# A change to a kernel

A Trainium2 kernel in raw Bass. Each change is traced through the code before it is run; then its result is given, and at the end why.

## The inputs

From the reference program:

~~~python
kernel_name = 'mk_early_fusion_d1_tok_img1024_r4_a06761'
~~~

The reference program's inputs, by name, type and shape:

~~~text
x: float32 [16, 3, 96, 96]
txt: float32 [16, 77, 256]
L0_tok_ln1_g: float32 [768]
L0_tok_ln1_b: float32 [768]
L0_tok_W_proj: float32 [768, 256]
L0_tok_b_proj: float32 [256]
L0_tok_ln2_g: float32 [256]
L0_tok_ln2_b: float32 [256]
L0_tok_cls_token: float32 [1, 1, 256]
L0_tok_pos_emb: float32 [1, 37, 256]
L0_attn_w_attn: float32 [768, 256]
L0_attn_w_proj: float32 [256, 256]
L0_ffn_gate_w: float32 [256, 8]
L0_ffn_w1: float32 [8, 256, 1024]
L0_ffn_b1: float32 [8, 1024]
L0_ffn_w2: float32 [8, 1024, 256]
L0_ffn_b2: float32 [8, 256]
~~~

## The kernel

This version passes the check below. Parts that the changes do not touch are left out, as marked.

~~~python
from contextlib import ExitStack
import concourse.bass as bass
from concourse import mybir
ALU = mybir.AluOpType
ACT = mybir.ActivationFunctionType
AX = mybir.AxisListType
F32 = mybir.dt.float32
BF16 = mybir.dt.bfloat16
F32R = mybir.dt.float32r
I32 = mybir.dt.int32
U32 = mybir.dt.uint32
LN_EPS = 1e-5
MASKED = -1e30
def loop_by(unroll, eng, count, step):
    rest = count % unroll
    for n in range(unroll + rest):
        step(n, n % unroll)
    with eng.Fori(1, count // unroll) as i:
        for n in range(rest, rest + unroll):
            step(unroll * i + n, n % unroll)
def fusion_program(nc, x, txt, ln1_g, ln1_b, w_patch, b_patch, ln2_g, ln2_b, cls_token, pos_emb,
                   w_attn, w_proj, gate_w, w1, b1, w2, b2, out):
    B, C, HH, _ = x.shape
    S, E = txt.shape[1:]
    PS = 16
    G = HH // PS
    T = 1 + G * G + S
    R = B * G
    PD = C * PS * PS
    PC = PD // 128
    EC = E // 128
    H, DK = 16, E // 16
    X, _, F = w1.shape
    FC = F // 128
    SLOT = 128
    NBLK = (B * T + X * (SLOT - 1)) // SLOT
    NBLK += NBLK % 2
    NFULL = -(-B * T // SLOT)
    RES = E
    NOBODY = 1 << 20
    FIRST = 13
    SECOND = B - FIRST
    EARLY = -(-(FIRST * T - X * (SLOT - 1)) // SLOT)
    LATE = NBLK - EARLY
    FULLS = FIRST * T // SLOT
    AWAY = 32 * SLOT
    RING = 4
    WHOLE = 2
    PIECES = 3
    HG = 4
    NG = H // HG
    PAIRS = 4
    OWN_MASKS = 2
    HALF = B // 2
    TILES = G
    WP = G // 2
    PROJ, LOGITS = EC * T, 2 * EC * T
    RANKS = EC * T
    TELLS = RANKS + (SECOND + 1) * X
    assert EARLY == RING and LATE >= (B * T - EARLY * SLOT + X * (SLOT - 1)) // SLOT
    assert EARLY + LATE <= AWAY // SLOT and FIRST + 1 >= B - 2
    token_rows = nc.dram_tensor("token_rows", [B * T, 2 * E], F32)
    out_rows = out.rearrange("b t d -> (b t) d")
    with ExitStack() as ctx:
        def sb(name, shape, dt=F32):
            return ctx.enter_context(nc.sbuf_tensor(name, shape, dt))
        def sem(name):
            return ctx.enter_context(nc.semaphore(name))
# ... lines 69 to 76 left out
        def carver(room):
            taken = [0]
            def carve(width):
                taken[0] += width
                assert taken[0] <= room.shape[1]
                return room[:, taken[0] - width:taken[0]]
            return carve
# ... lines 84 to 102 left out
        WORK = 5120
# ... lines 104 to 109 left out
        k_pair = carve(2 * EC * T).rearrange("p (c v t) -> p c v t", c=EC, v=2)
# ... lines 111 to 136 left out
        before = sb("before", [T, T], BF16)
        ones_bf = sb("ones_bf", [T, T], BF16)
        head_of = sb("head_of", [128, H // EC])
        in_pair = sb("in_pair", [128, 2])
        ones_pair = sb("ones_pair", [T, 2, 2 * DK])
        minus_half = sb("minus_half", [128, B])
# ... lines 143 to 200 left out
        bank = [ctx.enter_context(nc.psum_tensor(f"bank{i}", [128, 512], F32)) for i in range(8)]
# ... lines 202 to 235 left out
        pz_done = sem("pz_done")
        px_pool = sem("px_pool")
        pz_pool = sem("pz_pool")
        p_chain = sem("p_chain")
        pz_chain = sem("pz_chain")
        posb_done = sem("posb_done")
        wT_ps = sem("wT_ps")
        wT_copied = sem("wT_copied")
        ln1_chain = sem("ln1_chain")
        ln1_stats = sem("ln1_stats")
        ln1_pool = sem("ln1_pool")
        xn_scaled = sem("xn_scaled")
        xn_ready = sem("xn_ready")
        xnT_ps = sem("xnT_ps")
        xnT_copied = sem("xnT_copied")
        qk_ps = sem("qk_ps")
        q_copied = sem("q_copied")
        k_copied = sem("k_copied")
        v_ps = sem("v_ps")
        v_copied = sem("v_copied")
        scores_ps = sem("scores_ps")
        max_done = sem("max_done")
        shifted = sem("shifted")
        exp_done = sem("exp_done")
        pT_ps = sem("pT_ps")
        pT_copied = sem("pT_copied")
        pT2_copied = sem("pT2_copied")
        sums_ps = sem("sums_ps")
        masked = sem("masked")
        pv_ps = sem("pv_ps")
        rsum_done = sem("rsum_done")
        o_done = sem("o_done")
        proj_ps = sem("proj_ps")
        resid_done = sem("resid_done")
        ln2_chain = sem("ln2_chain")
        ln2_stats = sem("ln2_stats")
        ln2_pool = sem("ln2_pool")
# ... lines 273 to 305 left out
        PEELED = 4
        LN1_GROUPS = [range(0, 1), range(1, 2), range(2, 4)]
        LN1_AHEAD, LN1_TAIL = 4, len(LN1_GROUPS) - 4
        LN1_PLACES = [range(2, 3), range(3, 4), range(0, 2)]
        PATCH_LOADS = 16 * (PC // C)
        Z_LOADS = 16 * (3 + 2 * WP)
        ROW_LOADS = 16 * 2 * WP
        def attention_steps(eng, step):
            for s in range(PEELED):
                step(s, s % 2)
            with eng.Fori(PEELED // 2, (B - LN1_AHEAD) // 2) as i:
                step(2 * i, 0)
                step(2 * i + 1, 1)
            for s in range(B - LN1_AHEAD, B + 1):
                step(s, s % 2)
        def product_bank(t):
            return 4 + t % 2
        def patch_bank(w):
            return 6 if w == G - 1 else 2 * (w % 2)
        def entry(n):
            return n if not isinstance(n, int) or 0 <= n < B else None
        def early(index, least):
            return isinstance(index, int) and index < least
        block = ctx.enter_context(nc.Block())
        @block.sync
# ... lines 331 to 352 left out
            def place_tile(t):
                a, u = t // WP, t % WP
                sp.wait_ge(pz_done, t + 1)
                for v in range(2):
                    w = 1 + 2 * u + v
                    sp.dma_start(rows[w:w + G * (G - 1) + 1:G, a * HALF:(a + 1) * HALF, :],
                                 pz[v * half:(v + 1) * half, t, :]).then_inc(ld_rows[a], 16)
# ... lines 360 to 369 left out
            def keep(b, par):
                sp.wait_ge(x2n_ready, b + 1)
                sp.dma_start(token_rows[bass.ds(b * T, T), :], x2[:, par, :]).then_inc(st_x2[par], 16)
            def load_w1(k):
                e = sp.value_load(blk_ex[0:1, k:k + 1], min_val=0, max_val=X - 1)
                if k >= RING:
                    sp.wait_ge(hid_ps, 2 * (k - RING + 1))
                sp.dma_start(w1_now[:, k % RING], w1[bass.ds(e, 1)].rearrange("e (k p) f -> p (e k) f", p=128))\
                    .then_inc(ld_w1[k % RING], 16)
# ... lines 379 to 394 left out
        def _(pool):
# ... lines 396 to 434 left out
            def rstd(mv, rs, chain, base):
                n, m, _ = mv.shape
                pool.tensor_tensor(rs[:, :, 1], mv[:, :, 1], eps[0:n, 0:m], ALU.add).then_inc(chain, 1)
                pool.wait_ge(chain, base + 1)
                return pool.tensor_tensor(rs[:, :, 0], rs[:, :, 1], minus_half[0:n, 0:m], ALU.pow)
            def patch_rstd(w):
                pool.wait_ge(px_stats, w + 1)
                rstd(pmv[:, w:w + 1, :], prs[:, w:w + 1, :], px_pool, w).then_inc(px_rstd, 1)
            def tile_rstd(t):
                pool.wait_ge(pz_stats, t + 1)
                rstd(zmv[:, t:t + 1, :], zrs[:, t:t + 1, :], pz_pool, t).then_inc(pz_rstd, 1)
            def add_ln2_b(u):
                pool.tensor_tensor(pos_bc[:, u, :], pos_bc[:, u, :], ln2_b_bc, ALU.add).then_inc(posb_done, 1)
# ... lines 448 to 459 left out
            def ln1_rstd(n, places):
                g = slice(places.start, places.stop)
                pool.wait_ge(ln1_stats, n + 1)
                rstd(mv1[:, g, :], rs1[:, g, :], ln1_pool, 2 * n).then_inc(ln1_pool, 1)
                pool.wait_ge(ln1_pool, 2 * n + 2)
            def normalise(n, par):
                pool.tensor_tensor(xn[:, par, :], rows[:, n, :],
                                   mv1[:, par, 0:1].to_broadcast([T, E]), ALU.subtract).then_inc(xn_scaled, 1)
                pool.wait_ge(xn_scaled, n - 1)
                pool.tensor_tensor(xn[:, par, :], xn[:, par, :],
                                   rs1[:, par, 0:1].to_broadcast([T, E]), ALU.mult).then_inc(xn_ready, 1)
            ln1_rstd(0, LN1_PLACES[0])
            ln1_rstd(1, LN1_PLACES[1])
# ... lines 473 to 477 left out
            def load_block(k):
                if k >= RING:
                    pool.wait_ge(blk_done, k - RING + 1)
                known = B if k >= EARLY else FIRST
                pool.indirect_dma_start(
                    out=blk_in[:, k % RING, :], out_offset=None, in_=token_rows[0:known * T, :],
                    in_offset=bass.IndirectOffsetOnAxis(ap=from_row[:, k:k + 1].bitcast(U32), axis=0))\
                    .then_inc(ld_blk[k % RING], 16)
            def store_block(k):
                pool.wait_ge(blk_done, k + 1)
                pool.indirect_dma_start(
                    out=out_rows, out_offset=bass.IndirectOffsetOnAxis(ap=to_row[:, k:k + 1].bitcast(U32), axis=0),
                    in_=blk_out[:, k % 2, :], in_offset=None,
                    bounds_check=last_row, oob_is_err=False).then_inc(st_out[k % 2], 16)
            def attention(s, par):
                ahead, b, coming = entry(s + 2), entry(s - 1), entry(s + LN1_AHEAD)
                if ahead is not None:
                    pool.wait_ge(xnT_ps, s + 1)
                    normalise(ahead, par)
                if isinstance(s, int) and s == B:
                    for image in range(2):
                        pool.wait_ge(st_x2[image], 16 * ((FIRST + 1 - image) // 2))
                    pool.wait_ge(from_row_done, 1)
                    load_block(0)
                    load_block(1)
                if b is not None:
                    pool.wait_ge(ln2_stats, b + 1)
                    rstd(mv2[:, 1 - par:2 - par, :], rs2[:, 1 - par:2 - par, :], ln2_pool, b).then_inc(ln2_rstd, 1)
                if coming is not None:
                    ln1_rstd(coming + LN1_TAIL, range(par, par + 1))
            attention_steps(pool, attention)
            load_block(2)
# ... lines 510 to 525 left out
        def _(act):
# ... lines 527 to 535 left out
            def patch_evict(w):
                first = patch_bank(w)
                act.wait_ge(px_T, w + 1)
                for c in range(PC):
                    src = bank[first + c // 3][:, (c % 3) * R:(c % 3 + 1) * R]
                    ins = act.activation(pxT[:, c, w // 2, :, w % 2, :].rearrange("p a (h b) -> p a h b", h=G),
                                         src.rearrange("p (a b h) -> p a h b", a=2, h=G),
                                         ACT.Identity, bias=pg[:, c // 2, 1, c % 2:c % 2 + 1],
                                         scale=pg[:, c // 2, 0, c % 2:c % 2 + 1])
                ins.then_inc(px_Tcopied, 1)
            for w in range(G - 1):
                patch_evict(w)
            def keep_wT(g):
                act.wait_ge(wT_ps, g + 1)
                dst = w_attnT[:, :, g * 256:(g + 1) * 256] if g < 3 else w_projT[:, :, :]
                act.activation(dst, bank[6 + g % 2][:, :].rearrange("p (k n) -> p k n", k=EC), ACT.Copy)\
                   .then_inc(wT_copied, 1)
# ... lines 553 to 561 left out
            A, V, OX = bank[0], bank[1], bank[7]
            def copy_xnT(n, par):
                act.wait_ge(xnT_ps, n + 1)
                if not early(n, 2):
                    act.wait_ge(v_ps, n - 1)
                act.activation(xnT[:, par, :, :], V[:, E:E + EC * T].rearrange("p (k t) -> p k t", k=EC),
                               ACT.Copy).then_inc(xnT_copied, 1)
            def write_mask(g):
                act.activation(bank[2 + g][0:T, 0:HG * T], mask_f[:, :, :].rearrange("p h t -> p (h t)"),
                               ACT.Copy).then_inc(masked, 1)
            def copy_q(n):
                act.wait_ge(qk_ps, n + 1)
                if not early(n, 1):
                    act.wait_ge(scores_ps, NG * n)
                act.activation(q_sb, A[:, 0:EC * T].rearrange("p (c t) -> p c t", c=EC), ACT.Copy,
                               scale=float(DK) ** -0.5)\
                   .then_inc(q_copied, 1)
            def copy_k(n, v):
                act.activation(k_pair[:, :, v, :], A[:, EC * T:2 * EC * T].rearrange("p (c t) -> p c t", c=EC),
                               ACT.Identity, scale=in_pair[:, v:v + 1]).then_inc(k_copied, 1)
            def copy_v(n, par, more=True):
                act.wait_ge(v_ps, n + 1)
                if more:
                    act.wait_ge(xnT_ps, n + 2)
                if not early(n, 2):
                    act.wait_ge(pv_ps, n - 1)
                act.activation(v_pad[:, par, :, 0:4:3, :],
                               V[0:T, 0:E].rearrange("p (g v d) -> p g v d", g=H // 2, v=2), ACT.Copy)\
                   .then_inc(v_copied, 1)
            copy_xnT(0, 0)
            copy_q(0)
            copy_k(0, 0)
            copy_k(0, 1)
            copy_xnT(1, 1)
            copy_v(0, 0)
            def copy_x2T(r):
                act.wait_ge(x2T_ps, r + 1)
                if not early(r, 1):
                    act.wait_ge(logit_ps, r)
                act.activation(x2T[:, :, :], OX[:, 0:EC * T].rearrange("p (k t) -> p k t", k=EC),
                               ACT.Copy).then_inc(x2T_copied, 1)
            def keep_ranks():
                act.wait_ge(early_ranks_ps, 1)
                act.activation(count1[:, :], A[0:T, FIRST * X:(FIRST + 1) * X], ACT.Copy).then_inc(ranks_kept, 1)
                act.activation(ranks[:, 0:FIRST, :], A[0:T, 0:FIRST * X].rearrange("p (b x) -> p b x", x=X),
                               ACT.Copy).then_inc(ranks_kept, 1)
            def exp_logits(n, first, last):
                act.wait_ge(l_shifted, n + 1)
                act.activation(lexp[:, first:last, :], lexp[:, first:last, :], ACT.Exp).then_inc(l_exp, 1)
            def attention(s, par):
                f, n, m, r = entry(s), entry(s + 1), entry(s + 2), entry(s - 2)
                def copy_pT(g, copied=pT_copied):
                    act.wait_ge(pT_ps, NG * f + g + 1)
                    if g == 0 and not early(f, 1):
                        act.wait_ge(pv_ps, f)
                    act.activation(probsT[:, g, :, :, :],
                                   bank[2 + g][0:T, 0:HG * T].rearrange("p (c v t) -> p c v t", c=EC, v=2),
                                   ACT.Copy).then_inc(copied, 1)
                def exponentiate_scores():
                    act.wait_ge(max_done, NG * f + 1)
                    if not early(f, 1):
                        act.wait_ge(pT_ps, NG * (f - 1) + 1)
                    for h in range(HG):
                        ins = act.activation(probs[:, 0, h, :], bank[2][0:T, h * T:(h + 1) * T], ACT.Exp,
                                             bias=smax[:, 0, h:h + 1])
                    ins.then_inc(exp_done, 1)
                def exponentiate(g):
                    act.wait_ge(shifted, (NG - 1) * f + g)
                    act.activation(probs[:, g, :, :], probs[:, g, :, :], ACT.Exp).then_inc(exp_done, 1)
                if r is not None:
                    copy_x2T(r)
                if isinstance(s, int) and s == FIRST + 2:
                    exp_logits(0, 0, FIRST)
                    keep_ranks()
                if f is not None:
                    exponentiate_scores()
                    if n is not None:
                        copy_q(n)
                    exponentiate(1)
                    copy_pT(0)
                    exponentiate(2)
                    exponentiate(3)
                    copy_pT(1)
                    if n is None:
                        copy_pT(2, pT2_copied)
                    copy_pT(3)
                if n is not None:
                    act.wait_ge(pT2_copied, f + 1)
                    act.wait_ge(pT_copied, 3 * f + 3)
                    for g in range(NG - OWN_MASKS, NG):
                        write_mask(g)
                    copy_k(n, 0)
                    copy_k(n, 1)
                    copy_v(n, 1 - par, more=m is not None)
                if m is not None:
                    copy_xnT(m, par)
            attention_steps(act, attention)
            act.activation(unused[:, :], ones_f[0:1, 0:1], ACT.Gelu)
            act.wait_ge(blk_ex_done, 1)
            def upper_w2(k, e):
                for c in range(0, FC, FC // 2):
                    part = slice(c, c + FC // 2)
                    act.activation(w2_up[:, part, :], w2_sb[:, bass.ds(e, 1), part, :], ACT.Copy)\
                       .then_inc(w2_upper, 1)
            def expert(k, par, split=True):
                e = act.value_load(blk_ex[0:1, bass.ds(k, 1)], min_val=0, max_val=X - 1)
                for c in range(FC):
                    if c % 4 == 0:
                        act.wait_ge(hid_ps, 2 * k + c // 4 + 1)
                        if not early(k, 2):
                            act.wait_ge(y_ps, k - 1)
# ... lines 673 to 696 left out
        def _(pe):
            pe.wait_ge(pool_const, 7)
            def keep_awake(times, idle=bank[6]):
                for n in range(times):
                    pe.matmul(idle[0:T, 0:HG * T], ident_bf[:, :], mask_bf[:, :, :].rearrange("p h t -> p (h t)"),
                              start=True, stop=True)
            def patch_T(w):
                first = patch_bank(w)
                pe.wait_ge(px_norm, w + 1)
                if 2 <= w < G - 1:
                    pe.wait_ge(px_Tcopied, w - 1)
                for c in range(PC):
                    ins = pe.transpose(bank[first + c // 3][:, (c % 3) * R:(c % 3 + 1) * R],
                                       pxn[:, w % 4, c * 128:(c + 1) * 128], ident[0:R, 0:R])
                ins.then_inc(px_T, 1)
# ... lines 712 to 724 left out
            def weight_T(g):
                if g == 0:
                    pe.wait_ge(ld_nat, 32)
                if g >= 2:
                    pe.wait_ge(wT_copied, g - 1)
                for k in range(EC):
                    for i in range(2):
                        ins = pe.transpose(bank[6 + g % 2][:, k * 256 + i * 128:k * 256 + (i + 1) * 128],
                                           w_nat[:, 2 * g + i, k * 128:(k + 1) * 128], ident[:, :])
                ins.then_inc(wT_ps, 1)
# ... lines 735 to 766 left out
            A, V, O, OX = bank[0], bank[1], bank[6], bank[7]
            def norm_T(n, par):
                pe.wait_ge(xn_ready, n + 1)
                for k in range(EC):
                    ins = pe.transpose(V[:, E + k * T:E + (k + 1) * T], xn[:, par, k * 128:(k + 1) * 128],
                                       ident[0:T, 0:T])
                ins.then_inc(xnT_ps, 1)
            def project_qk(n, par):
                pe.wait_ge(xnT_copied, n + 1)
                for m in range(2 * EC):
                    for k in range(EC):
                        ins = pe.matmul(A[:, m * T:(m + 1) * T], w_attnT[:, k, m * 128:(m + 1) * 128],
                                        xnT[:, par, k, :], start=(k == 0), stop=(k == EC - 1))
                ins.then_inc(qk_ps, 1)
            def project_v(n, par):
                for k in range(EC):
                    ins = pe.matmul(V[0:T, 0:E], xnT[:, par, k, :], w_attnT[:, k, 2 * E:3 * E],
                                    start=(k == 0), stop=(k == EC - 1))
                ins.then_inc(v_ps, 1)
            def mask(g):
                pe.matmul(bank[2 + g][0:T, 0:HG * T], ident_bf[:, :],
                          mask_bf[:, :, :].rearrange("p h t -> p (h t)"), start=True, stop=False)
            picks = chosen_bf[:, :, :].rearrange("p b x -> p (b x)")
            def early_ranks():
                pe.wait_ge(chosen_done, 1)
                pe.matmul(A[0:T, 0:(FIRST + 1) * X], before[:, :], picks[:, 0:(FIRST + 1) * X], start=True, stop=False)
                for d in range(1, FIRST + 1):
                    ins = pe.matmul(A[0:T, d * X:(FIRST + 1) * X], ones_bf[:, :], picks[:, 0:(FIRST + 1 - d) * X],
                                    start=False, stop=(d == FIRST))
                ins.then_inc(early_ranks_ps, 1)
            def late_ranks():
                width = (SECOND + 1) * X
                pe.wait_ge(chosen_done, 2)
                pe.matmul(OX[0:T, RANKS:RANKS + width], before[:, :], picks[:, FIRST * X:], start=True, stop=False)
                for d in range(1, SECOND + 1):
                    ins = pe.matmul(OX[0:T, RANKS + d * X:RANKS + width], ones_bf[:, :],
                                    picks[:, FIRST * X:(B + 1 - d) * X], start=False, stop=(d == SECOND))
                ins.then_inc(rank_ps, 1)
            def tell(out, tagged, images, first, last):
                for b in range(images):
                    ins = pe.matmul(out, in_slot[:, b, :], tagged[:, b, first:last, :].rearrange("p f k -> p (f k)"),
                                    start=(b == 0), stop=(b == images - 1))
                return ins
            def normed_T(r, par):
                pe.wait_ge(x2n_ready, r + 1)
                for k in range(EC):
                    ins = pe.transpose(OX[:, k * T:(k + 1) * T], x2[:, par, k * 128:(k + 1) * 128],
                                       ident[0:T, 0:T])
                ins.then_inc(x2T_ps, 1)
            def find_logits(r):
                pe.wait_ge(x2T_copied, r + 1)
                for k in range(EC):
                    ins = pe.matmul(OX[0:T, LOGITS:LOGITS + X], x2T[:, k, :], gate_sb[:, k, :],
                                    start=(k == 0), stop=(k == EC - 1))
                ins.then_inc(logit_ps, 1)
# ... lines 822 to 831 left out
            def attention(s, par):
                f, n, m, b, r = entry(s), entry(s + 1), entry(s + 2), entry(s - 1), entry(s - 2)
                def probs_T(g):
                    pe.wait_ge(exp_done, NG * f + g + 1)
                    for i in range(HG):
                        ins = pe.matmul(bank[2 + g][0:T, i * T:(i + 1) * T], probs[:, g, i, :], ident[0:T, 0:T],
                                        start=(i == 0), stop=(i == HG - 1), is_transpose=True)
                    ins.then_inc(pT_ps, 1)
                def probs_copied(g):
                    if g == 2:
                        pe.wait_ge(pT2_copied, f + 1)
                    else:
                        pe.wait_ge(pT_copied, 3 * f + min(g, 2) + 1)
                def next_mask(g):
                    probs_copied(g)
                    mask(g)
                if f is not None:
                    pe.wait_ge(q_copied, f + 1)
                    pe.wait_ge(k_copied, 2 * f + 2)
                    if not early(f, 1):
                        pe.wait_ge(masked, OWN_MASKS * f + 1)
                    for c in range(EC):
                        for j in range(PAIRS):
                            rows_j = slice(32 * j, 32 * j + 32)
                            ins = pe.matmul(bank[2 + j][0:T, c * 2 * T:(c + 1) * 2 * T], q_sb[rows_j, c, :],
                                            k_pair[rows_j, c, :, :].rearrange("p v t -> p (v t)"), start=False,
                                            stop=(c == EC - 1), skip_group_check=not early(f, 1) and j >= NG - OWN_MASKS)
                            if c == EC - 1:
                                ins.then_inc(scores_ps, 1)
                if early(s, 1):
                    pe.wait_ge(xnT_copied, 2)
                    project_v(0, 0)
                if r is not None:
                    if b is not None:
                        pe.wait_ge(rsum_done, b + 1)
                    normed_T(r, par)
                if isinstance(s, int) and s == FIRST + 2:
                    early_ranks()
                if n is not None:
# ... lines 871 to 892 left out
                if f is not None:
# ... lines 894 to 915 left out
                    for c in range(EC):
                        for v in range(2):
                            for j in range(PAIRS):
                                out = O[32 * j:32 * j + 32, c * T:(c + 1) * T]
                                ins = pe.matmul(out, v_pad[:, par, PAIRS * c + j, 2 * v:2 * v + 2, :]
                                                .rearrange("p u d -> p (u d)"), probsT[:, j, c, v, :],
                                                start=(c == 0 and v == 0), stop=(v == 1), skip_group_check=True)
                    ins.then_inc(pv_ps, 1)
            attention_steps(pe, attention)
            def block_T(k, slot):
                pe.wait_ge(ld_blk[slot], 16 // RING * (k - slot) + 16)
                if early(k, 1):
                    pe.wait_ge(resid_done, B)
                else:
                    pe.wait_ge(blkT_copied, k)
                for c in range(EC):
                    ins = pe.transpose(bank[6][:, c * 128:(c + 1) * 128],
                                       blk_in[:, slot, c * 128:(c + 1) * 128], ident[:, :])
                ins.then_inc(blkT_ps, 1)
# ... lines 935 to 948 left out
            def down(k, par, halves=range(2)):
                if halves[0] == 0:
                    pe.wait_ge(act_split, k - WHOLE + 1)
                    pe.wait_ge(blk_done, k - 1)
                for c in range(halves[0] * FC // 2, (halves[-1] + 1) * FC // 2):
                    if c % (FC // 2) == 0:
                        pe.wait_ge(w2_split, 2 * (k - WHOLE) + c // (FC // 2) + 1)
                    for n, (a, w) in enumerate(((act_up, w2_up), (act_up, w2_low), (act_low, w2_up))):
                        ins = pe.matmul(bank[4 + par][:, 0:E], a[:, c, :], w[:, c, :],
                                        start=(c == 0 and n == 0), stop=(c == FC - 1 and n == 2))
                if c == FC - 1:
                    ins.then_inc(y_ps, 1)
            def whole_expert(k):
                return pe.value_load(blk_ex[0:1, k:k + 1], min_val=0, max_val=X - 1)
            def down_whole(k, par, e, half):
                if half == 0 and not early(k, 2):
                    pe.wait_ge(blk_done, k - 1)
                pe.wait_ge(gelu_done, 2 * k + half + 1)
                for c in range(half * FC // 2, (half + 1) * FC // 2):
                    ins = pe.matmul(bank[4 + par][:, 0:E], actT[:, par, c, :], w2_sb[:, bass.ds(e, 1), c, :],
                                    start=(c == 0), stop=(c == FC - 1))
                if half:
                    ins.then_inc(y_ps, 1)
            def turn(k, slot, more=True):
                par = slot % 2
                hidden(k + 1, (slot + 1) % RING)
                if more:
                    block_T(k + 2, (slot + 2) % RING)
                down(k, par)
# ... lines 978 to 1024 left out
        def _(dve):
            patches = px.rearrange("r c (p w q) -> r c w p q", p=PS, w=G)
            def patch_stats(w):
                for c in range(C):
                    if w == 0:
                        dve.wait_ge(ld_x[c], 16)
                    ins = dve.bn_stats(px_six[:, w, c, :], patches[:, c, w])
                ins.then_inc(p_chain, 1)
                dve.wait_ge(p_chain, w + 1)
                dve.bn_aggr(pmv[:, w, :], px_six[:, w, :, :]).then_inc(px_stats, 1)
            def patch_norm(w):
                dve.wait_ge(px_rstd, w + 1)
                if w >= 4:
                    dve.wait_ge(px_T, w - 3)
                dve.tensor_scalar(pxn[:, w % 4, :].rearrange("r (c p q) -> r c p q", c=C, p=PS),
                                  patches[:, :, w], pmv[:, w, 0:1], prs[:, w, 0:1],
                                  ALU.subtract, ALU.mult).then_inc(px_norm, 1)
            def last_evict():
                w = G - 1
                first = patch_bank(w)
                dve.wait_ge(px_T, w + 1)
                for c in range(PC):
                    src = bank[first + c // 3][:, (c % 3) * R:(c % 3 + 1) * R]
                    ins = dve.tensor_scalar(pxT[:, c, w // 2, :, w % 2, :].rearrange("p a (h b) -> p a h b", h=G),
                                            src.rearrange("p (a b h) -> p a h b", a=2, h=G),
                                            pg[:, c // 2, 0, c % 2:c % 2 + 1], pg[:, c // 2, 1, c % 2:c % 2 + 1],
                                            ALU.mult, ALU.add)
                ins.then_inc(last_Tcopied, 1)
            def tile_stats(t):
                z = pz[:, t, :]
                dve.wait_ge(pz_ps, t + 1)
                dve.tensor_tensor(z, bank[product_bank(t)][0:R, 0:E], b_patch_bc, ALU.add).then_inc(pz_biased, 1)
                dve.wait_ge(pz_biased, t + 1)
                dve.bn_stats(pz_six[:, t, :], z).then_inc(pz_chain, 1)
                dve.wait_ge(pz_chain, t + 1)
                dve.bn_aggr(zmv[:, t, :], pz_six[:, t, :]).then_inc(pz_stats, 1)
                dve.wait_ge(pz_stats, t + 1)
                dve.scalar_tensor_tensor(out=z, in0=z, scalar=zmv[:, t, 0:1], in1=ln2_g_bc,
                                         op0=ALU.subtract, op1=ALU.mult).then_inc(pz_scaled, 1)
            def tile_rows(t):
                z = pz[:, t, :]
                if t < WP:
                    dve.wait_ge(posb_done, t + 1)
                dve.wait_ge(pz_scaled, t + 1)
                dve.wait_ge(pz_rstd, t + 1)
                dve.scalar_tensor_tensor(out=z, in0=z, scalar=zrs[:, t, 0:1], in1=pos_bc[:, t % WP, :],
                                         op0=ALU.mult, op1=ALU.add).then_inc(pz_done, 1)
            dve.wait_ge(pool_const, 8)
            dve.tensor_reduce(in_pair[:, :], head_of[:, :].rearrange("p (j v) -> p v j", v=2), AX.X, ALU.add)\
# ... lines 1074 to 1097 left out
            def gather_ln1(n, entries, places):
                for b, place in zip(entries, places):
                    ins = dve.bn_stats(six1[:, place, :], rows[:, b, :])
                ins.then_inc(ln1_chain, 1)
                dve.wait_ge(ln1_chain, n + 1)
            def aggregate_ln1(places):
                for place in places:
                    ins = dve.bn_aggr(mv1[:, place, :], six1[:, place, :])
                ins.then_inc(ln1_stats, 1)
            def ln1_statistics(n, entries, places):
                gather_ln1(n, entries, places)
                aggregate_ln1(places)
            dve.wait_ge(ld_txt, 32)
            dve.wait_ge(ld_rows[0], ROW_LOADS)
            def ln1_norm(b):
                dve.wait_ge(ln1_pool, 2 * b + 2)
                place = LN1_PLACES[b].start
                dve.tensor_scalar(xn[:, b, :], rows[:, b, :], mv1[:, place, 0:1], rs1[:, place, 0:1],
                                  ALU.subtract, ALU.mult).then_inc(xn_ready, 1)
            ln1_statistics(0, LN1_GROUPS[0], LN1_PLACES[0])
            ln1_statistics(1, LN1_GROUPS[1], LN1_PLACES[1])
# ... lines 1119 to 1126 left out
            def link(ins):
                ins.then_inc(r_chain, 1)
                steps[0] += 1
            def linked():
                dve.wait_ge(r_chain, steps[0])
            def then(*results):
                for ins in results:
                    link(ins)
                linked()
            def largest_logit(first, last):
                dve.wait_ge(logit_kept, last)
                link(dve.tensor_reduce(lmax[:, first:last], logits[:, first:last, :], AX.X, ALU.max))
            def shift_logits(first, last):
                shape = [T, last - first, X]
                over_x = lmax[:, first:last].unsqueeze(2).to_broadcast(shape)
                linked()
                dve.tensor_tensor(lexp[:, first:last, :], logits[:, first:last, :], over_x, ALU.subtract)\
                   .then_inc(l_shifted, 1)
                link(dve.tensor_tensor(lkey[:, first:last, :], logits[:, first:last, :], over_x, ALU.is_equal))
            def number_largest(first, last):
                key = lkey[:, first:last, :]
                linked()
                link(dve.scalar_tensor_tensor(out=key, in0=key, scalar=float(-X),
                                              in1=expert_no[:, :].unsqueeze(1).to_broadcast([T, last - first, X]),
                                              op0=ALU.mult, op1=ALU.add))
            def first_largest(first, last):
                linked()
                link(dve.tensor_reduce(lfirst[:, first:last], lkey[:, first:last, :], AX.X, ALU.min))
            def choose(first, last):
                over_x = lfirst[:, first:last].unsqueeze(2).to_broadcast([T, last - first, X])
                linked()
                link(dve.tensor_tensor(chosen[:, first:last, :], lkey[:, first:last, :], over_x, ALU.is_equal))
                if first:
                    dve.wait_ge(early_ranks_ps, 1)
                linked()
                dve.tensor_copy(chosen_bf[:, first:last, :], chosen[:, first:last, :]).then_inc(chosen_done, 1)
            def compare_counts():
                dve.wait_ge(ranks_kept, 1)
                link(dve.tensor_tensor(many[:, :, 0:FULLS], count1[:, :].unsqueeze(2).to_broadcast([T, X, FULLS]),
                                       filled[:, 1:FULLS + 1].unsqueeze(1).to_broadcast([T, X, FULLS]), ALU.is_ge))
            def sum_full():
                linked()
                link(dve.tensor_reduce(nfull[:, :], many[:, :, 0:FULLS], AX.X, ALU.add))
            def end_full():
                linked()
                link(dve.tensor_tensor_scan(early_end[:, 1:], ones_f[:, :], nfull[:, :], 0.0, ALU.mult, ALU.add))
            def cap_full():
                linked()
                link(dve.tensor_scalar(early_end[:, 1:], early_end[:, 1:], float(EARLY), None, ALU.min))
            def compare_blocks(n, ends):
                linked()
                link(dve.tensor_tensor(blk_cmp[:, 0:n, :], blk_no[0:1, 0:n].unsqueeze(2).to_broadcast([1, n, X]),
                                       ends.unsqueeze(1).to_broadcast([1, n, X]), ALU.is_ge))
            def count_ends(n):
                linked()
                link(dve.tensor_reduce(blk_ex_f[:, 0:n], blk_cmp[:, 0:n, :], AX.X, ALU.add))
            def keep_experts(first, n):
                linked()
                dve.tensor_scalar(blk_ex[:, first:first + n], blk_ex_f[:, 0:n], float(X - 1), None, ALU.min)\
                   .then_inc(blk_ex_done, 1)
            def early_slots():
                dve.wait_ge(ranks_kept, 2)
                link(dve.scalar_tensor_tensor(out=slot_of[:, 0:FIRST, :],
                                              in0=early_end[:, 0:X].unsqueeze(1).to_broadcast([T, FIRST, X]),
                                              scalar=float(SLOT), in1=ranks[:, 0:FIRST, :],
                                              op0=ALU.mult, op1=ALU.add))
            def find_left_over():
                linked()
                link(dve.scalar_tensor_tensor(out=left_over[:, :, :],
                                              in0=early_end[:, 1:].unsqueeze(1).to_broadcast([T, FIRST, X]),
                                              scalar=float(SLOT), in1=slot_of[:, 0:FIRST, :],
                                              op0=ALU.mult, op1=ALU.is_le))
            def push_left_over():
                linked()
                link(dve.scalar_tensor_tensor(out=slot_of[:, 0:FIRST, :], in0=left_over[:, :, :], scalar=float(AWAY),
                                              in1=slot_of[:, 0:FIRST, :], op0=ALU.mult, op1=ALU.add))
            def own_slots(n):
                linked()
                link(dve.tensor_tensor(slot_of[:, 0:n, :], slot_of[:, 0:n, :], chosen[:, 0:n, :], ALU.mult))
            def sum_slots(n):
                linked()
                link(dve.tensor_reduce(pos_f[:, 0:n], slot_of[:, 0:n, :], AX.X, ALU.add))
            def whole_slots(n):
                linked()
                link(dve.tensor_copy(pos[:, 0:n], pos_f[:, 0:n]))
            def part_slots(n):
                linked()
                link(dve.tensor_scalar(slot_i[:, 0, 0:n], pos[:, 0:n], SLOT - 1, None, ALU.bitwise_and))
                link(dve.tensor_scalar(slot_i[:, 1, 0:n], pos[:, 0:n], SLOT.bit_length() - 1, None,
                                       ALU.arith_shift_right))
            def cast_slots(n):
                linked()
                link(dve.tensor_copy(slot_f[:, :, 0:n], slot_i[:, :, 0:n]))
            def find_blocks(into, n, first, blocks):
                linked()
                link(dve.tensor_tensor(into[:, :, :], slot_f[:, 1, 0:n].unsqueeze(2).to_broadcast([T, n, blocks]),
                                       blk_no[:, first:first + blocks].unsqueeze(1).to_broadcast([T, n, blocks]),
                                       ALU.is_equal))
            def find_slots(first, last):
                shape = [T, last - first, SLOT]
                dve.tensor_tensor(in_slot[:, first:last, :], slot_f[:, 0, first:last].unsqueeze(2).to_broadcast(shape),
                                  slot_no[:, :].unsqueeze(1).to_broadcast(shape), ALU.is_equal)\
                   .then_inc(in_slot_done, 1)
            def tag(into, blocks, first, last):
                shape = [T, into.shape[1], last - first, into.shape[3]]
                linked()
                return dve.tensor_tensor(into[:, :, first:last, :], blocks[:, :, :].unsqueeze(2).to_broadcast(shape),
                                         tags[:, 0:into.shape[1], first:last].unsqueeze(3).to_broadcast(shape),
                                         ALU.mult)
            def read_tokens(bank_part, first, n):
                link(dve.tensor_copy(token_of[:, first:first + n], bank_part[:, 0:n]))
                linked()
                link(dve.scalar_tensor_tensor(out=token_of[:, first:first + n], in0=token_of[:, first:first + n],
                                              scalar=float(T), in1=bank_part[:, n:2 * n],
                                              op0=ALU.mult, op1=ALU.add))
                linked()
                dve.tensor_scalar(from_row[:, first:first + n], token_of[:, first:first + n], float(-T), 0.0,
                                  ALU.add, ALU.max).then_inc(from_row_done, 1)
            def sum_exps(part):
                link(dve.tensor_reduce(lsum[:, part], lexp[:, part, :], AX.X, ALU.add))
                linked()
                link(dve.reciprocal(weight[:, part], lsum[:, part]))
            def weight_piece(part, n):
                linked()
                link(dve.tensor_copy(tags[:, part, 2 + n], weight[:, part]))
            def rest_of_weight(part, n):
                linked()
                link(dve.tensor_tensor(weight[:, part], weight[:, part], tags[:, part, 2 + n], ALU.subtract))
            def read_weights(bank_part, first, n):
                return dve.tensor_reduce(slot_weight[:, first:first + n],
                                         bank_part.rearrange("p (n k) -> p k n", n=PIECES), AX.X, ALU.add)
            dve.wait_ge(pool_const, 14)
            A, V, O, OX = bank[0], bank[1], bank[6], bank[7]
            first_part, second_part = slice(0, FIRST), slice(FIRST, B)
            def keep_logits(r):
                dve.wait_ge(logit_ps, r + 1)
                dve.tensor_copy(logits[:, r, :], OX[0:T, LOGITS:LOGITS + X]).then_inc(logit_kept, 1)
            def ln2_norm(b, par):
                dve.wait_ge(ln2_rstd, b + 1)
                if not early(b, 2):
                    dve.wait_ge(x2T_ps, b - 1)
                dve.tensor_scalar(x2[:, par, 0:E], x2[:, par, RES:RES + E], mv2[:, par, 0:1],
                                  rs2[:, par, 0:1], ALU.subtract, ALU.mult).then_inc(x2n_ready, 1)
            def attention(s, par):
                f, b, r, coming = entry(s), entry(s - 1), entry(s - 2), entry(s + LN1_AHEAD)
                choosing = isinstance(s, int) and s == FIRST + 1
                routing = isinstance(s, int) and s == FIRST + 2
                ending = isinstance(s, int) and s == B
                def largest(g):
                    dve.wait_ge(scores_ps, NG * f + g + 1)
                    dve.tensor_reduce(smax[:, g, :], bank[2 + g][0:T, 0:HG * T].rearrange("p (h t) -> p h t", h=HG),
                                      AX.X, ALU.max, negate=(g == 0)).then_inc(max_done, 1)
                def subtract_largest(g):
                    dve.wait_ge(max_done, NG * f + g + 1)
                    if g == 1 and not early(f, 1):
                        dve.wait_ge(pT_ps, NG * f)
                    dve.tensor_tensor(probs[:, g, :, :],
                                      bank[2 + g][0:T, 0:HG * T].rearrange("p (h t) -> p h t", h=HG),
                                      smax[:, g, :].unsqueeze(2).to_broadcast([T, HG, T]),
                                      ALU.subtract).then_inc(shifted, 1)
                if ending:
                    dve.wait_ge(tokens_ps, 1)
                    read_tokens(V, 0, EARLY)
                if b is not None:
                    dve.wait_ge(sums_ps, b + 1)
                    dve.reciprocal(rsum, OX[:, EC * T:2 * EC * T]).then_inc(rsum_done, 1)
                if f is not None and b is not None:
                    largest(0)
                    largest(1)
                if b is not None:
                    dve.wait_ge(pv_ps, b + 1)
                    dve.wait_ge(rsum_done, b + 1)
                    if not early(b, 1):
                        dve.wait_ge(proj_ps, b)
                    dve.tensor_tensor(oT.rearrange("p k t -> p (k t)"), O[:, 0:EC * T], rsum, ALU.mult)\
                       .then_inc(o_done, 1)
                if f is not None:
# ... lines 1304 to 1332 left out
                if b is not None:
# ... lines 1334 to 1339 left out
                        largest_logit(0, FIRST)
                    if routing:
                        push_left_over()
                    if ending:
                        rest_of_weight(first_part, 0)
                    dve.wait_ge(resid_done, b + 1)
                    dve.bn_stats(six2[:, 1 - par, :], res).then_inc(ln2_chain, 1)
                    if choosing:
                        shift_logits(0, FIRST)
                    if routing:
                        own_slots(FIRST)
                    if ending:
                        weight_piece(first_part, 1)
                    dve.wait_ge(ln2_chain, b + 1)
                if r is not None and not choosing:
                    keep_logits(r)
                if b is not None:
                    dve.bn_aggr(mv2[:, 1 - par, :], six2[:, 1 - par, :]).then_inc(ln2_stats, 1)
                if f is not None and not routing:
                    dve.wait_ge(pT_ps, NG * f + 3)
                    if not early(f, 1):
                        dve.wait_ge(pv_ps, f)
                    dve.tensor_copy(probsT[:, 2, :, :, :],
                                    bank[4][0:T, 0:HG * T].rearrange("p (c v t) -> p c v t", c=EC, v=2))\
                       .then_inc(pT2_copied, 1)
                if coming is not None:
                    if isinstance(s, int) and s + LN1_AHEAD == HALF - 1:
                        dve.wait_ge(ld_rows[1], ROW_LOADS)
                    gather_ln1(coming + LN1_TAIL, [coming], range(par, par + 1))
                    dve.wait_ge(xn_ready, s + 3)
                if choosing:
                    number_largest(0, FIRST)
                    first_largest(0, FIRST)
                    choose(0, FIRST)
                if routing:
                    sum_slots(FIRST)
                    whole_slots(FIRST)
                    part_slots(FIRST)
                    cast_slots(FIRST)
                    find_blocks(in_blk1, FIRST, 0, EARLY)
                    find_slots(0, FIRST)
                    tag(tagged1, in_blk1, 0, 2).then_inc(tokens_tagged, 1)
                if ending:
                    rest_of_weight(first_part, 1)
                    weight_piece(first_part, 2)
                    tag(tagged1, in_blk1, 2, 2 + PIECES).then_inc(weights_tagged, 1)
                elif b is not None:
                    ln2_norm(b, 1 - par)
                if coming is not None:
                    aggregate_ln1(range(par, par + 1))
            attention_steps(dve, attention)
            def copy_block(k, par):
                dve.wait_ge(blkT_ps, k + 1)
                if not early(k, 2):
                    dve.wait_ge(hid_ps, 2 * (k - 1))
                dve.tensor_copy(blkT[:, par, :, :], bank[6][:, 0:E].rearrange("p (c t) -> p c t", c=EC))\
                   .then_inc(blkT_copied, 1)
            def expert_of(k, known):
                base, off = k
                if off not in known:
                    known[off] = dve.value_load(blk_ex[0:1, bass.ds(base + off, 1)], min_val=0, max_val=X - 1)
                return known[off]
            def split_act(k, par):
                dve.wait_ge(gelu_done, 2 * k + 2)
                if not early(k, WHOLE + 1):
                    dve.wait_ge(y_ps, k)
                dve.tensor_copy(act_up[:, :, :], actT[:, par]).then_inc(act_upper, 1)
                dve.wait_ge(act_upper, k - WHOLE + 1)
                dve.tensor_tensor(act_low[:, :, :], actT[:, par], act_up[:, :, :].bitcast(F32), ALU.subtract)\
                   .then_inc(act_split, 1)
            def lower_w2(k, half, e):
                part = slice(half * FC // 2, (half + 1) * FC // 2)
                dve.wait_ge(w2_upper, 2 * (k - WHOLE) + half + 1)
                dve.tensor_tensor(w2_low[:, part, :], w2_sb[:, bass.ds(e, 1), part, :],
                                  w2_up[:, part, :].bitcast(F32), ALU.subtract).then_inc(w2_split, 1)
            def finish_block(k, slot, e):
# ... lines 1416 to 1420 left out
                dve.scalar_tensor_tensor(out=y, in0=b2_bc[:, e, :], scalar=slot_weight[:, bass.ds(k, 1)],
                                         in1=blk_in[:, slot, RES:RES + E], op0=ALU.mult, op1=ALU.add)\
                   .then_inc(y_begun, 1)
                dve.wait_ge(y_begun, k + 1)
                dve.wait_ge(y_ps, k + 1)
                dve.scalar_tensor_tensor(out=y, in0=bank[4 + par][:, 0:E], scalar=slot_weight[:, bass.ds(k, 1)],
                                         in1=y, op0=ALU.mult, op1=ALU.add).then_inc(blk_done, 1)
            def turn(base, off, slot, known):
                k = base + off
                split_act(k, slot % 2)
                for half in range(2):
                    lower_w2(k, half, expert_of((base, off), known))
                copy_block(k + 2, slot % 2)
                finish_block(k - 1, (slot - 1) % RING, expert_of((base, off - 1), known))
# ... lines 1435 to 1440 left out
            link(dve.tensor_scalar(away[:, :], pos_f[:, 0:FIRST], float(EARLY * SLOT), float(AWAY),
                                   ALU.is_lt, ALU.mult))
            keep_logits(B - 1)
            largest_logit(FIRST, B)
# ... lines 1445 to 1458 left out
            then(dve.tensor_reduce(nblk[:, :], many[:, :, :], AX.X, ALU.add))
            then(dve.tensor_tensor_scan(blk_end[:, :], ones_f[:, :], nblk[:, :], 0.0, ALU.mult, ALU.add))
            then(dve.tensor_tensor(late_end[:, :], blk_end[:, :], early_end[:, 1:], ALU.subtract))
            link(dve.scalar_tensor_tensor(out=start[:, :], in0=late_end[:, :], scalar=float(EARLY), in1=nblk[:, :],
                                          op0=ALU.add, op1=ALU.subtract))
            compare_blocks(LATE, late_end[0:1, :])
            link(dve.scalar_tensor_tensor(out=slot_of[:, :, :], in0=start[:, :].unsqueeze(1).to_broadcast([T, B, X]),
                                          scalar=float(SLOT), in1=ranks[:, :, :], op0=ALU.mult, op1=ALU.add))
            count_ends(LATE)
            own_slots(B)
# ... lines 1469 to 1500 left out
            then(dve.tensor_scalar(vacant[:, late_blocks], token_of[:, late_blocks], float(T), float(NOBODY),
                                   ALU.is_lt, ALU.mult))
            then(dve.tensor_tensor(vacant[:, late_blocks], vacant[:, late_blocks], token_of[:, late_blocks], ALU.add))
            dve.tensor_scalar(to_row[:, late_blocks], vacant[:, late_blocks], float(-T), None, ALU.add)\
# ... lines 1505 to 1524 left out
_INS = ["x", "txt", "L0_tok_ln1_g", "L0_tok_ln1_b", "L0_tok_W_proj", "L0_tok_b_proj", "L0_tok_ln2_g",
        "L0_tok_ln2_b", "L0_tok_cls_token", "L0_tok_pos_emb", "L0_attn_w_attn", "L0_attn_w_proj",
        "L0_ffn_gate_w", "L0_ffn_w1", "L0_ffn_b1", "L0_ffn_w2", "L0_ffn_b2"]
def kernel(**inputs):
# ... lines 1529 to 1534 left out
    for name in _INS:
        a = _np.ascontiguousarray(inputs[name])
        arrays[f"in_{name}_dram"] = a
        args.append(nc.dram_tensor(f"in_{name}_dram", a.shape, _mybir.dt.from_np(a.dtype),
# ... lines 1539 to 1542 left out
    args.append(nc.dram_tensor("out_0_dram", shape, _mybir.dt.float32, kind="ExternalOutput").ap())
# ... lines 1544 to 1547 left out
~~~

## The check

Each version is built for the chip and then run in the instruction-level simulator with its race detector on. The run must end, and the outputs must be finite and agree with the reference within bounds. A version can fail by a data race, a semaphore race, a deadlock, NaN or inf, wrong values, a read of memory that it has not written, or a refusal by the build. The simulator fills memory that was never written with NaN and refuses most reads of bytes that still belong to an earlier tile.

## Change 1, to the kernel above

~~~diff
--- before.py
+++ after.py
@@ -251,6 +251,7 @@
         qk_ps = sem("qk_ps")
         q_copied = sem("q_copied")
         k_copied = sem("k_copied")
+        k2_copied = sem("k2_copied")
         v_ps = sem("v_ps")
         v_copied = sem("v_copied")
         scores_ps = sem("scores_ps")
@@ -577,6 +578,7 @@
                                scale=float(DK) ** -0.5)\
                    .then_inc(q_copied, 1)
             def copy_k(n, v):
+                act.wait_ge(k2_copied, n + 1)
                 act.activation(k_pair[:, :, v, :], A[:, EC * T:2 * EC * T].rearrange("p (c t) -> p c t", c=EC),
                                ACT.Identity, scale=in_pair[:, v:v + 1]).then_inc(k_copied, 1)
             def copy_v(n, par, more=True):
@@ -591,7 +593,6 @@
             copy_xnT(0, 0)
             copy_q(0)
             copy_k(0, 0)
-            copy_k(0, 1)
             copy_xnT(1, 1)
             copy_v(0, 0)
             def copy_x2T(r):
@@ -651,7 +652,6 @@
                     for g in range(NG - OWN_MASKS, NG):
                         write_mask(g)
                     copy_k(n, 0)
-                    copy_k(n, 1)
                     copy_v(n, 1 - par, more=m is not None)
                 if m is not None:
                     copy_xnT(m, par)
@@ -847,7 +847,8 @@
                     mask(g)
                 if f is not None:
                     pe.wait_ge(q_copied, f + 1)
-                    pe.wait_ge(k_copied, 2 * f + 2)
+                    pe.wait_ge(k_copied, f + 1)
+                    pe.wait_ge(k2_copied, f + 1)
                     if not early(f, 1):
                         pe.wait_ge(masked, OWN_MASKS * f + 1)
                     for c in range(EC):
@@ -1267,8 +1268,12 @@
                     dve.wait_ge(x2T_ps, b - 1)
                 dve.tensor_scalar(x2[:, par, 0:E], x2[:, par, RES:RES + E], mv2[:, par, 0:1],
                                   rs2[:, par, 0:1], ALU.subtract, ALU.mult).then_inc(x2n_ready, 1)
+            def copy_odd_k(n):
+                dve.wait_ge(q_copied, n + 1)
+                dve.tensor_scalar(k_pair[:, :, 1, :], A[:, EC * T:2 * EC * T].rearrange("p (c t) -> p c t", c=EC),
+                                  in_pair[:, 1:2], None, ALU.mult).then_inc(k2_copied, 1)
             def attention(s, par):
-                f, b, r, coming = entry(s), entry(s - 1), entry(s - 2), entry(s + LN1_AHEAD)
+                f, n, b, r, coming = entry(s), entry(s + 1), entry(s - 1), entry(s - 2), entry(s + LN1_AHEAD)
                 choosing = isinstance(s, int) and s == FIRST + 1
                 routing = isinstance(s, int) and s == FIRST + 2
                 ending = isinstance(s, int) and s == B
@@ -1355,6 +1360,8 @@
                     keep_logits(r)
                 if b is not None:
                     dve.bn_aggr(mv2[:, 1 - par, :], six2[:, 1 - par, :]).then_inc(ln2_stats, 1)
+                if n is not None and f is not None:
+                    copy_odd_k(n)
                 if f is not None and not routing:
                     dve.wait_ge(pT_ps, NG * f + 3)
                     if not early(f, 1):
@@ -1387,6 +1394,7 @@
                     ln2_norm(b, 1 - par)
                 if coming is not None:
                     aggregate_ln1(range(par, par + 1))
+            copy_odd_k(0)
             attention_steps(dve, attention)
             def copy_block(k, par):
                 dve.wait_ge(blkT_ps, k + 1)
~~~

### Trace

1. The diff, hunk by hunk.
 - A new semaphore `k2_copied` is declared.
 - ACT `copy_k` gains `act.wait_ge(k2_copied, n + 1)`.
 - The ACT prologue loses `copy_k(0, 1)`.
 - The ACT attention step loses `copy_k(n, 1)`, so `k_copied` now rises by one per image.
 - The PE wait `k_copied, 2 * f + 2` becomes `k_copied, f + 1` plus `k2_copied, f + 1`.
 - DVE gains `copy_odd_k(n)`. It reads bank 0 (`A`) and `in_pair[:, 1:2]`, and writes `k_pair[:, :, 1, :]`. DVE `attention` also unpacks `n`.
 - The DVE step calls `copy_odd_k(n)` after `bn_aggr` and before the `pT2_copied` copy.
 - DVE calls `copy_odd_k(0)` before `attention_steps`.

2. Sizes. FIRST is 13, and `FIRST + 1 >= B - 2` bounds B at 16. The values below use B = 16. `attention_steps` then runs s = 0..3 peeled, 4..11 in the Fori (i = 2..5), and 12..16 peeled.

3. Do the counts agree?
 - ACT makes one `k_copied` increment per image: `copy_k(0, 0)` in the prologue, then n = 1..15 for s = 0..14.
 - DVE makes one `k2_copied` increment per image: `copy_odd_k(0)`, then `if n is not None and f is not None`. The second gives n = 1..15 for s = 0..14.
 - At s = 15 `entry(16)` is None, and at s = 16 f is None, so neither engine copies.
 - PE at f = 0 waits for 1 and 1, at f = 7 for 8 and 8, and at f = 15 for 16 and 16. The last producers give 16 and 16, so the counts match.
 - Inside the Fori, `2 * i + 1` passes through `entry` unchanged and `n + 1` is an expression, as in the existing waits.

4. Does `copy_odd_k(n)` read A before the product is there? It waits for `q_copied` at n+1. That increment rides on the ACT `copy_q(n)`, which waited `act.wait_ge(qk_ps, n + 1)`. `ins.then_inc(qk_ps, 1)` is on the last matmul of `project_qk`, after the K columns `EC*T:2*EC*T`, because m runs to `2 * EC`. The Trainium skill's page "TensorE: Matmul & The Clock Gate" states that matmuls complete in program order, so one increment on the last covers all. The read is ordered through ACT.

5. Can the DVE write to `k_pair[:, :, 1, :]` overtake the PE scores of image f, which read both halves? `copy_q(n)` waits `scores_ps, NG * n` for n at or above 1.
 - For n = 1 this is 4, and the four `ins.then_inc(scores_ps, 1)` at `c == EC - 1` of f = 0 make exactly 4.
 - For n = 8 it is 32, and for n = 15 it is 60, which is all the scores of images 0..14.
 - DVE starts only after `copy_q(n)` has completed, so the write-after-read is closed by that ACT wait. For n = 0 no scores came before.

6. Can PE overwrite A while DVE still reads it? The printed writers of A are `project_qk` and `early_ranks`.
 - In step s, PE first passes `pe.wait_ge(k2_copied, f + 1)`, which means the DVE read of image f has finished. The code for n comes after it.
 - `early_ranks()` runs at s = 15, after the wait for `k2_copied` at 16.
 - The PE lines 871 to 892 that hold the step's products are left out. They stand after these waits in any case.

7. Do ACT and DVE read bank 0 at once? The skill's PSUM page says that even two reads by different engines on one bank and quadrant collide.
 - `copy_q(n)` finishes before `q_copied` lets DVE in.
 - `copy_k(n, 0)`, the next ACT access to A, waits for `k2_copied` at n+1, set by the completed DVE instruction.
 - Between them the printed ACT work uses `probs` and banks 2 to 5. The mask writes go to `bank[2 + g]` for g = 2, 3, which are banks 4 and 5.
 - `copy_q(n+1)` follows `copy_k(n, 0)` on ACT.
 - `keep_ranks` reads A at s = 15, where DVE makes no odd copy.
 The added wait in `copy_k` is what separates the two engines.

8. Do the two halves of `k_pair` conflict? DVE writes v = 1 and ACT writes v = 0, on disjoint columns, and ACT follows DVE through `k2_copied`. PE waits for both semaphores before its matmul reads `k_pair[rows_j, c, :, :]`, so no half is stale or unwritten. `k_pair` is carved from a shared room, on columns of its own. The deleted ACT write came after `copy_q(0)` and so does the new one, so it inherits ACT's preceding order.

9. Is `in_pair` safe to read on DVE itself? DVE wrote it by `tensor_reduce`, and the DVE page warns that a same-engine scalar read-after-write needs a semaphore. The increment's target is in left-out lines. In the unchanged prologue ACT `copy_k(0, 0)` read `in_pair` directly after `copy_q(0)` with no wait between, so whatever wait orders that read stands no later than the waits inside `copy_q(0)`. DVE waits for the `q_copied` increment of that instruction, so the producer's completion reaches DVE through it. The read is ordered.

10. Does the prologue hang? ACT stops at `copy_k(0, 0)` until DVE reaches `copy_odd_k(0)`.
 - DVE must first finish the LN1 statistics, the rest of its prologue and `dve.wait_ge(pool_const, 14)`.
 - The printed waits there are on loads, Pool, PE's patch phase (`px_T`, `pz_ps`) and DVE's own chains. Lines 1119 to 1126 are left out.
 - What ACT now holds back is `copy_xnT(1, 1)` and `copy_v(0, 0)`. `xnT_copied` at 2 is used by PE at s = 0 for `project_v(0, 0)`, after PE's own `k2_copied` wait.
 - Pool's `normalise` needs `xnT_ps`, a PE increment from `norm_T`.
 No printed line leads from DVE's prologue back to the held ACT work.

11. Does a middle step hang? At f = 5, n = 6, DVE waits for `q_copied` at 7.
 - `copy_q(6)` needs `max_done` at 21, through the `exponentiate_scores` before it. DVE's `largest(0)` gives that earlier in the step, since its call stands before the resid work.
 - It needs `scores_ps` at 24, which are the PE scores at the step's head, and `qk_ps` at 7.
 - The next DVE wait is `pT_ps, NG * f + 3` = 23. That needs transposes behind the exponentials `exponentiate(1)` and `(2)`, which ACT issues after `copy_q(n)`. So the new wait asks for an event already upstream of the following one.
 - ACT's `k2_copied` wait follows its `pT2_copied` wait, and DVE issues the odd copy before the pT2 copy. No cycle forms.
 - At s = 14, `choosing` adds no wait on PE ranks, because `choose(0, FIRST)` skips that branch. At s = 15 there is no odd copy.

12. Is the new instruction legal? VectorE reads fp32 PSUM as its only PSUM input, takes a [128, 1] pointer scalar, and writes SBUF. Both tensor shapes are [128, EC, T]. The `None` second scalar with one op matches `cap_full`. `A` is bound in the DVE body before the call. ACT computed Identity(scale·x), and DVE multiplies by the same scalar column 1, so the value is the same. One more semaphore is added; the full total is not printed, nor how many of the 256 on the core, of which some are reserved, are left.

13. Weighing. No fault was found in counts, ordering, bank use or values. The riskiest access is the DVE read of bank 0 beside ACT's reads of the same bank. It is closed by `dve.wait_ge(q_copied, n + 1)` on one side and `act.wait_ge(k2_copied, n + 1)` on the other. Left-out lines that might wait on the old `k_copied` counts are the remaining uncertainty. The version is expected to pass.

Verdict before the run: it passes the check (chance of passing: 91 in 100).

### Result

The version passed the check. It also gave the right result on a Trainium2 chip.

## Why change 1 passed

A near version failed with a data race:

~~~text
PsumBankConflict: PSUM bank conflict (core 0): DVE READ(bank0) and the earlier Activation READ(bank0) both use PSUM bank 0, partitions 0-31, and nothing orders them: the earlier instruction is Activation instruction #44 and engine DVE is only synchronized with Activation instructions through #42.
Prior Instruction I-930 : ACT Activation out=[dt.float32@work_set+2220:[[5120, 128], [228, 2], [1, 114]]] in=[dt.float32@bank0_set+228:[[512, 128], [1, 228]], 0, dt.float32@in_pair_set:[[2, 128], [1, 1]], 0] func=ActivationFunctionType.Identity  update:S[k_copied]++1
[cut]
~~~

From that version to this one:

~~~diff
--- before.py
+++ after.py
@@ -579,4 +579,5 @@
                    .then_inc(q_copied, 1)
             def copy_k(n, v):
+                act.wait_ge(k2_copied, n + 1)
                 act.activation(k_pair[:, :, v, :], A[:, EC * T:2 * EC * T].rearrange("p (c t) -> p c t", c=EC),
                                ACT.Identity, scale=in_pair[:, v:v + 1]).then_inc(k_copied, 1)
@@ -1269,5 +1270,5 @@
                                   rs2[:, par, 0:1], ALU.subtract, ALU.mult).then_inc(x2n_ready, 1)
             def copy_odd_k(n):
-                dve.wait_ge(qk_ps, n + 1)
+                dve.wait_ge(q_copied, n + 1)
                 dve.tensor_scalar(k_pair[:, :, 1, :], A[:, EC * T:2 * EC * T].rearrange("p (c t) -> p c t", c=EC),
                                   in_pair[:, 1:2], None, ALU.mult).then_inc(k2_copied, 1)
@@ -1360,4 +1361,6 @@
                 if b is not None:
                     dve.bn_aggr(mv2[:, 1 - par, :], six2[:, 1 - par, :]).then_inc(ln2_stats, 1)
+                if n is not None and f is not None:
+                    copy_odd_k(n)
                 if f is not None and not routing:
                     dve.wait_ge(pT_ps, NG * f + 3)
@@ -1392,6 +1395,4 @@
                 if coming is not None:
                     aggregate_ln1(range(par, par + 1))
-                if n is not None and f is not None:
-                    copy_odd_k(n)
             copy_odd_k(0)
             attention_steps(dve, attention)
~~~

The easiest place to break is PSUM bank 0. ACT's `copy_q` and `copy_k` and the new DVE `copy_odd_k` all read it on the same partitions. The rule comes from the skill's PSUM page, and the message agrees: two engines may not access one bank and quadrant at once, reads included.

Here the three reads form a chain. `dve.wait_ge(q_copied, n + 1)` puts the DVE read after `copy_q(n)`, and `act.wait_ge(k2_copied, n + 1)` puts `copy_k(n, 0)` after the DVE read.

The near version had only `dve.wait_ge(qk_ps, n + 1)`, which shows PE finished but does not order DVE against ACT's reads of the same product, and `copy_k` had no wait. The repair also moves the in-step call ahead of the `pT2_copied` copy; that move alone does not put the DVE read after `copy_q(n)`. The message names that gap: Activation instruction #44 reads bank 0 at column 228 and updates `k_copied`, so it is `copy_k`. DVE is synchronized with Activation only through #42. The message names no image; the first one is likely.

The `q_copied` wait also keeps `k_pair` safe, since `copy_q(n)` waits `scores_ps, NG * n`. PE cannot refill bank 0 early, because the step for image f first waits `k_copied, f + 1` and `k2_copied, f + 1`.

The trace in hindsight. The forecast was right. Step 7 decided it: it found both waits that separate the engines on bank 0, the pair the near version lacked. Step 6 is false in one detail: `project_qk` and `early_ranks` are not the only printed writers of bank 0, since `patch_T` also writes it when `patch_bank(w)` is 0. Those writes belong to the earlier patch phase, and its conclusion about the attention steps stands. The counts hold when redone: for f = 5, `q_copied` 7, `max_done` 21, `scores_ps` 24 and `pT_ps` 23. Steps 6 and 10 rested partly on left-out lines. Step 9 inferred the order of `in_pair` from the unchanged ACT read, with the producer's increment left out. The pass settles the doubts about left-out waits on `k_copied`, a prologue hang and the semaphore total, and the right result on the chip agrees with it.

To carry over. When part of a PSUM evacuation moves to another engine, check that each of its reads is ordered both after the old engine's earlier read of that bank and before its next one; a wait on the PE producer alone does not separate two readers.
